# A change to a kernel

A Trainium2 kernel in raw Bass. Each change is traced through the code before it is run; then its result is given, and at the end why.

## The inputs

From the reference program:

~~~python
kernel_name = 'mk_adj_preln_d2_adj_r2_c84d4b'
_drawn_inputs = setup_inputs
def setup_inputs(seed: int=0):
    np.random.seed(seed)
    _w = jnp.asarray
    def _rec_inputs():
        import jax
        import jax.numpy as jnp
        _gk = jax.random.key(seed)
        x = -9.806e-05 + 1 * jax.random.normal(jax.random.fold_in(_gk, 1), (4096, 128), jnp.float32)
        _a = jax.random.bernoulli(jax.random.fold_in(_gk, 2), 0.00390625, (4096, 4096))
        _a = jnp.logical_or(_a, jnp.swapaxes(_a, -1, -2))
        _a = jnp.logical_or(_a, jnp.eye(4096, dtype=bool))
        _af = _a.astype(jnp.float32)
        _af = _af * jax.random.uniform(jax.random.fold_in(_gk, 3), (4096, 4096), jnp.float32, 0.05, 1)
        adj = _af
        return (x, adj)
    x, adj = _rec_inputs()
    def _L0_gnn_setup():
        import jax, jax.numpy as jnp
        import numpy as np
        def _lap_mul(A, x):
            d = 1.0 / jnp.sqrt(jnp.sum(A, axis=-1))
            return d[:, None] * (A @ (d[:, None] * x))
        key = jax.random.key(seed)
        k1, k2, k3, k4, k5, k6 = jax.random.split(key, 6)
        N, D_IN, D_OUT = (2048, 128, 128)
        x = jax.random.normal(k1, (N, D_IN), dtype=jnp.float32)
        A = jax.random.uniform(k2, (N, N), dtype=jnp.float32)
        s1 = 1.0 / np.sqrt(D_IN)
        W1 = jax.random.uniform(k3, (D_IN, D_OUT), minval=-s1, maxval=s1, dtype=jnp.float32)
        b1 = jax.random.uniform(k4, (D_OUT,), minval=-s1, maxval=s1, dtype=jnp.float32)
        W2 = jax.random.uniform(k5, (D_IN, D_OUT), minval=-s1, maxval=s1, dtype=jnp.float32)
        b2 = jax.random.uniform(k6, (D_OUT,), minval=-s1, maxval=s1, dtype=jnp.float32)
        return {'x': x, 'A': A, 'W1': W1, 'b1': b1, 'W2': W2, 'b2': b2, 'sigma': 1, 'k': 4}
    _L0_gnn_all = _L0_gnn_setup()
    _L0_gnn_in = {k: v for k, v in _L0_gnn_all.items() if k in ('W1', 'b1', 'W2', 'b2')}
    del _L0_gnn_all
    def _L1_gnn_setup():
        import jax, jax.numpy as jnp
        import numpy as np
        N = 8192
        F_IN = 128
        F_OUT = 128
        key = jax.random.key(seed)
        k1, k2, k3, k4 = jax.random.split(key, 4)
        x = jax.random.normal(k1, (N, F_IN), dtype=jnp.float32)
        adj = jax.random.uniform(k2, (N, N), dtype=jnp.float32)
        bound = 1.0 / np.sqrt(2 * F_IN)
        W = jax.random.uniform(k3, (F_OUT, 2 * F_IN), minval=-bound, maxval=bound, dtype=jnp.float32)
        b = jax.random.uniform(k4, (F_OUT,), minval=-bound, maxval=bound, dtype=jnp.float32)
        return {'x': x, 'adj': adj, 'W': W, 'b': b}
    _L1_gnn_all = _L1_gnn_setup()
    _L1_gnn_in = {k: v for k, v in _L1_gnn_all.items() if k in ('W', 'b')}
    del _L1_gnn_all
    return {'x': x, 'adj': adj, 'L0_gnn_W1': _L0_gnn_in['W1'], 'L0_gnn_b1': _L0_gnn_in['b1'], 'L0_gnn_W2': _L0_gnn_in['W2'], 'L0_gnn_b2': _L0_gnn_in['b2'], 'L1_gnn_W': _L1_gnn_in['W'], 'L1_gnn_b': _L1_gnn_in['b']}
def setup_inputs(seed=0):
    import zlib
    import numpy as np
    out = dict(_drawn_inputs(seed))
    spreads = {}
    factors = {'L0_gnn_W1': 5.883, 'L0_gnn_b1': 8.0, 'L1_gnn_b': 5.22}
    for name, (base, spread) in spreads.items():
        noise = np.random.default_rng([zlib.crc32(name.encode()), seed]).standard_normal(out[name].shape)
        drawn = base * np.exp(spread * noise) if base else spread * noise
        out[name] = jnp.asarray(drawn.astype(out[name].dtype))
    for name, factor in factors.items():
        out[name] = (out[name] * factor).astype(out[name].dtype)
    return out
~~~

## The kernel

This version passes the check below. Parts that the changes do not touch are left out, as marked.

~~~python
from contextlib import ExitStack
import concourse.bass as bass
from concourse import mybir
F32 = mybir.dt.float32
F32R = mybir.dt.float32r
U32 = mybir.dt.uint32
ACT = mybir.ActivationFunctionType
ALU = mybir.AluOpType
AX_X = mybir.AxisListType.X
N = 4096
F = 128
P = 128
QD = 4
R = 32
TILES = N // P
U = 4
GROUPS = TILES // U
# ... lines 18 to 21 left out
CHUNKS = GROUPS // CHUNK_UNITS
SLOTS = 4
TSLOTS = 4
TOPK = 4
BLK = 64
BLOCKS = N // BLK
QUADS = TILES // 4
VIA = 3
LN_EPS = 1e-5
DMA = 16
def gnn_kernel(nc, x, adj, W1, b1, W2, b2, W, b, out):
# ... lines 33 to 36 left out
    table = nc.dram_tensor("neighbour_table", (N, F), F32).ap()
# ... lines 38 to 44 left out
    with ctx:
# ... lines 46 to 57 left out
        ys = sb("ys", [P, TILES, F])
# ... lines 59 to 67 left out
        z_st = sb("z_st", [P, U, F])
# ... lines 69 to 80 left out
        part = sb("part", [P, 2, CHUNKS, U * QD])
# ... lines 82 to 94 left out
        bi8 = sb("bi8", [P, VIA, 8], U32)
# ... lines 96 to 101 left out
        ys_g = ys[:].rearrange("p (u g) f -> p g u f", g=GROUPS)
        deg_g = deg[:].rearrange("p (u g) -> p g u", g=GROUPS)
        dinv_g = dinv[:].rearrange("p (u g) -> p g u", g=GROUPS)
        idx_via = idx[:, 0:VIA * QUADS]
# ... lines 106 to 113 stand in the diff
        sq_rows_g = sq_rows[:].rearrange("p q (u g) s -> p g u q s", g=GROUPS)
        out_t_m = out_t[:].rearrange("p (u Q r) -> p Q u r", u=U, Q=QD)
        def by_block(flat):
            return flat.rearrange("p (Q u r) -> p Q u r", Q=QD, u=U)
        xs_m = [xs_g[:, g].rearrange("p u (Q r) -> p Q u r", r=R) for g in range(GROUPS)]
        stats = out_t[:, 2 * F:2 * F + TILES * 6].rearrange("p (t k) -> p t k", k=6)
        w_raw = out_t[:, 0:2 * F]
        keys = [araw[:, i].rearrange("p c k -> p (c k)") for i in range(4)]
        hw_sb = tr[:, 2:4].rearrange("p a b (c f) -> p (a b c) f", f=F)
        decode_st = z_st[:].rearrange("p u f -> p (u f)")
        VIA_ALL = QUADS * VIA
        blocks, place, key_place, beyond, step = [
            decode_st[:, i * VIA_ALL * TOPK:(i + 1) * VIA_ALL * TOPK].rearrange("p (t k) -> p t k", k=TOPK) for i in range(5)]
        step = step[:, :, 0:TOPK - 1]
        cand_f = [t_st[:, 0:2].rearrange("p k f -> p (k f)"), t_st[:, 2:4].rearrange("p k f -> p (k f)"), out_t[:, 0:TOPK * BLK]]
        cand = [c.rearrange("p (k f) -> p k f", k=TOPK) for c in cand_f]
        def wide(b):
            return b.rearrange("p q t s -> p (q t s)")
        gath = wide(zt_lo[:].bitcast(F32)).rearrange("p (i u k f) -> p i u k f", i=2, u=U, k=TOPK)
        h_hi, h_lo = [wide(b[:]).rearrange("p (t f) -> p t f", f=F) for b in (zt_hi, sq_rows)]
# ... lines 134 to 139 stand in the diff
        ring_hi = tr_r[:]
        in_araw = araw[:, SLOTS - 1].rearrange("p m k -> p (m k)").rearrange("p (j u k) -> p j u k", j=CHUNK_UNITS, u=U)
        units_t = [tr[:, i] for i in range(TSLOTS)] + [z[:, i] for z in units_z for i in range(2)]
# ... lines 143 to 145 left out
        RAW_B = SLOTS - 1
        ps = ctx.enter_context(nc.psum_tensor("ps", [P, 8, 512], F32))
        acc = [ps[:, 0], ps[:, 1]]
# ... lines 149 to 160 left out
        u_used = sem("u_used")
# ... lines 162 to 179 left out
        hw_in = sem("hw_in")
# ... lines 181 to 183 left out
        z_done = sem("z_done")
# ... lines 185 to 194 left out
        key_ev = sem("key_ev")
        max_done = sem("max_done")
        top_kept = [sem(f"top_kept{i}") for i in range(4)]
# ... lines 198 to 207 left out
        blocks_kept = sem("blocks_kept")
# ... lines 209 to 212 left out
        decode = sem("decode")
# ... lines 214 to 218 left out
        gw_ready = sem("gw_ready")
        table_out = sem("table_out")
# ... lines 221 to 230 left out
        kept = sem("kept")
        last_bias = sem("last_bias")
        dinv_done = sem("dinv_done")
        s_clipped = sem("s_clipped")
        s_summed = sem("s_summed")
        y_hi_done = sem("y_hi_done")
        y_lo_done = sem("y_lo_done")
# ... lines 238 to 249 left out
        units = units_a + units_b
        UNITS_A = len(units_a)
# ... lines 252 to 263 stand in the diff
            if g % CHUNK_UNITS:
                order_a.append((g - 1, g))
# ... lines 266 to 334 left out
        def _(sp):
            for q in range(QD):
                for g in range(GROUPS):
                    sp.dma_start(xs_g[R * q:R * q + R, g], x_v[q, g // 2, g % 2]).then_inc(x_in, DMA)
            sp.dma_start(w_raw, W).then_inc(w_in, DMA)
            sp.dma_start(w2s[:], W2).then_inc(w_in, DMA)
            sp.dma_start(w1s[:], W1).then_inc(w_in, DMA)
            sp.dma_start(bias[:], b1.partition_broadcast(P)).then_inc(bias_in, DMA)
            def keep_unit(n):
# ... lines 344 to 357 stand in the diff
                keep_unit(n)
            sp.wait_ge(z_mm, GROUPS)
            for q in range(QD):
                for g in range(GROUPS):
                    sp.dma_start(xs_g[R * q:R * q + R, g], x_v[q, g // 2, g % 2]).then_inc(x_again, DMA)
            sp.wait_ge(z_done, GROUPS)
            sp.dma_start(bias[:], b2.partition_broadcast(P)).then_inc(bias_in, DMA)
            def keys_store(quad, p):
                for c in range(4):
                    if c == 0 and not (isinstance(quad, int) and quad == 0):
                        wait_alone(sp, cand_in[p], quad * CAND)
                    wait_alone(sp, key_ev, quad * 16 + (4 * p + c + 1))
                    sp.dma_start(keys_lane[p][:, c * 1024:c * 1024 + 1024], keys[p][:, c * 1024:c * 1024 + 1024]).then_inc(keys_out[p], DMA)
            keys_store(0, 0)
            sp.wait_ge(t_used, USED1)
            for p in range(2):
                sp.wait_ge(z_out[p], GROUPS // 2 * QD * DMA)
            for i in range(len(units_t)):
                sp.wait_ge(at_out[i], STORED[i])
            for q in range(QD):
                sp.dma_start(hw_sb[R * q:R * q + R], hw_tv[q]).then_inc(hw_in, DMA)
# ... lines 379 to 383 left out
            def load_freed(p):
                for half in range(CHUNK_UNITS):
                    load_unit(0, p * CHUNK_UNITS + half)
            for p in range(VIA):
# ... lines 388 to 411 stand in the diff
            for p in range(2):
                sp.wait_ge(z_out[p], GROUPS * QD * DMA)
        @block.gpsimd
        def _(gp):
# ... lines 416 to 418 left out
            fold_v = fold[:].rearrange("p (a b) -> p a b", b=R)
            for q in range(QD):
                gp.affine_select(out=fold_v, in_=fold_v, compare_op=ALU.not_equal, fill=1.0, base=-R * q,
                                 pattern=[[0, QD], [-1, R]], channel_multiplier=1).then_inc(consts, 1)
                gp.wait_ge(consts, 2 + q)
            def read_blocks(quad, p):
                if not isinstance(quad, int):
                    wait_alone(gp, cand_used, quad * VIA + (p - 2))
                wait_alone(gp, block_places, quad * VIA + (p + 1))
                gp.tensor_scalar(block_row[:, p], bi8[:, p, 0:TOPK], lane_rows[:, 0:1], None, ALU.add).then_inc(rows_ready, 1)
                gp.tensor_copy(blocks[:, bass.ds(quad + p * QUADS, 1), :].rearrange("p o k -> p (o k)"), bi8[:, p, 0:TOPK]).then_inc(blocks_kept, 1)
                wait_alone(gp, rows_ready, quad * VIA + (p + 1))
                wait_alone(gp, keys_out[p], quad * (4 * DMA) + 4 * DMA)
                for kk in range(TOPK):
                    gp.indirect_dma_start(
                        out=cand[p][:, kk, :], out_offset=None, in_=keys_dram[p],
                        in_offset=bass.IndirectOffsetOnAxis(ap=block_row[:, p, kk:kk + 1], axis=0),
                        bounds_check=P * BLOCKS - 1).then_inc(cand_in[p], DMA)
            def keep_top(quad, p):
                it = quad + p * QUADS
                if p == VIA:
                    gp.wait_ge(max_done, quad + 1)
                else:
# ... lines 442 to 447 stand in the diff
                return gp.tensor_tensor(four, four, bias[:].unsqueeze(1).broadcast_to([P, 4, F]), ALU.add)
            gp.wait_ge(x_again, X_IN)
            gp.wait_ge(bias_in, 2 * DMA)
            for p in range(VIA):
# ... lines 452 to 485 stand in the diff
                    gp.wait_ge(gath_in[i], (g - i) * (GATHER // 2))
                src = idx_g[:, g] if isinstance(g, int) else idx_g[:, bass.ds(g, 1)].rearrange("p o u k -> p (o u) k")
                gp.tensor_copy(idx_st[:, i].rearrange("p (u k) -> p u k", u=U), src).then_inc(idx_ready, 1)
                wait_alone(gp, idx_ready, g + 1)
                for u in range(U):
                    for k in range(TOPK):
                        gp.indirect_dma_start(
# ... lines 493 to 501 stand in the diff
            gp.wait_ge(bias_in, 3 * DMA)
            for g in range(GROUPS):
                gp.wait_ge(q_done, GROUPS + g + 1)
                gp.tensor_tensor(xs_g[:, g], xs_g[:, g], bias[:].unsqueeze(1).broadcast_to([P, U, F]), ALU.add).then_inc(last_bias, 1)
        @block.scalar
        def _(act):
            def normalize(g):
                for u in range(U):
                    t = GROUPS * u + g
                    act.activation(hs[:, t], xs[:, t], ACT.Relu, bias=negmr[:, t:t + 1], scale=tmp32[:, t:t + 1]).then_inc(h_done, 1)
            n_sums = 0
            def row_sums(g, c):
# ... lines 514 to 517 left out
                for m in range(QD * U):
                    if n_sums + m >= U:
                        act.wait_ge(junk_written, n_sums + m - U + 1)
                    act.activation(junk[(m // 2) % 2][:, m % 2 * CHUNK_COLS:(m % 2 + 1) * CHUNK_COLS], araw[:, c, m], ACT.Copy,
                                   accum_out=part[:, g % 2, c, m:m + 1]).then_inc(junk_written, 1)
# ... lines 523 to 594 left out
            def stage_tile(it, par):
                dst_h = zs_hi[:, par].rearrange("p (q s) -> p q s", s=R)
                dst_l = zs_lo[:, par].rearrange("p (q s) -> p q s", s=R)
                act.activation(dst_h, zt_hi[:, :, bass.ds(it, 1), :].rearrange("p q o s -> p q (o s)"), ACT.Copy).then_inc(zs_ready, 1)
                act.activation(dst_l, zt_lo[:, :, bass.ds(it, 1), :].rearrange("p q o s -> p q (o s)"), ACT.Copy).then_inc(zs_ready, 1)
            def leave(quad, p):
                it = quad * 4 + p
                for c in range(4):
                    if c == 0 and not (isinstance(quad, int) and quad == 0):
                        if p < VIA:
                            act.wait_ge(block_maxima, quad * VIA + (p - 2))
# ... lines 606 to 609 left out
                    act.activation(keys[p][:, c * 1024:c * 1024 + 1024],
                                   ps[:, 2 * c:2 * c + 2].rearrange("p a b -> p (a b)"), ACT.Identity,
                                   bias=nsq[:, bass.ds(quad + p * QUADS, 1)], scale=2.0).then_inc(key_ev, 1)
            def leave_quad(quad, staged):
                for p in range(4):
                    leave(quad, p)
                    if p < 2:
# ... lines 617 to 626 stand in the diff
                act.activation(vals_u[:, :, cols], vals_u[:, :, cols], ACT.Exp, scale=-0.5).then_inc(s_exp, 1)
            def second_root(phase):
                act.wait_ge(deg2, phase + 1)
                act.activation(tmp_u[:, :, PHASES[phase]], tmp_u[:, :, PHASES[phase]], ACT.Sqrt).then_inc(deg2_root, 1)
            act.wait_ge(zl_done, GROUPS)
            for par in range(2):
                stage_tile(par * QUADS, par)
# ... lines 634 to 636 left out
            leave_quad(0, 4)
# ... lines 638 to 647 stand in the diff
            def evacuate(g, bank, used, turn):
                act.wait_ge(u_used, used)
                act.wait_ge(z_mm, turn)
                act.wait_ge(z_done, turn)
                act.activation(out_t_m, by_block(acc[bank]), ACT.Copy).then_inc(acc_read, 1)
            def spread_second(g):
                act.wait_ge(var_ready, g + 2)
                act.activation(tmp32[:, 0:U], tmp32[:, 0:U], ACT.Sqrt).then_inc(sd_done, 1)
            def normalize_second(g):
                act.wait_ge(kept, g + 1)
                act.wait_ge(zt_mm, g + GROUPS)
                act.wait_ge(z_done, g + GROUPS + 1)
                for u in range(U):
                    ins = act.activation(z_st[:, u], xs[:, g + GROUPS * u], ACT.Relu, bias=negmr[:, u:u + 1], scale=tmp32[:, u:u + 1])
                ins.then_inc(h2_done, 1)
                act.wait_ge(h2_done, g + 1)
                act.activation(hi_g[:, g], z_st[:], ACT.Copy).then_inc(h_hi_done, 1)
            def transposed_second(g):
                act.wait_ge(zt_mm, g + GROUPS + 1)
                act.wait_ge(q_mm, g + GROUPS)
# ... lines 668 to 693 stand in the diff
                for q in range(QD):
                    act.dma_start(out_v[q, g % 2, :, g // 2], src[R * q:R * q + R]).then_inc(z_out[g % 2], DMA)
            for g in range(GROUPS):
                for j in range(GROUPS):
                    split_high(g + GROUPS, j)
# ... lines 699 to 715 left out
        def _(v):
# ... lines 717 to 725 left out
            def unit(n, raw):
                g, j = units[n]
                before = last_before(n)
                if before is not None:
                    v.wait_ge(at_out[unit_place[n]], stores_before(unit_place[n], n))
                    v.wait_ge(t_used, used_after[before])
                src = raw.rearrange("p m (s t h) -> p h t m s", h=CHUNK_UNITS, s=R)[:, j % CHUNK_UNITS]
                v.transpose(units_t[unit_place[n]].rearrange("p t (m s) -> p t m s", s=R), src).then_inc(t_ready, 1)
# ... lines 734 to 816 left out
            for m in range(len(units_b)):
                chunk = m // CHUNK_UNITS
                raw = chunk % RAW_B
# ... lines 820 to 831 left out
            def search_blocks(quad, p):
# ... lines 833 to 842 left out
                else:
                    wait_alone(v, key_ev, quad * 16 + (4 * p + 4))
                    v.tensor_reduce(bmax[:], key_blocks, axis=AX_X, op=ALU.max).then_inc(block_maxima, 1)
                wait_alone(v, block_maxima, quad * VIA + (p + 1))
                v.max(bm8[:], bmax[:]).then_inc(best_blocks, 1)
                if not (isinstance(quad, int) and quad == 0):
                    wait_alone(v, blocks_kept, quad * VIA + (p - 2))
                wait_alone(v, best_blocks, quad * VIA + (p + 1))
                v.max_index(bi8[:, p], bm8[:], bmax[:]).then_inc(block_places, 1)
            def search(quad):
                if not (isinstance(quad, int) and quad == 0):
                    wait_alone(v, top_kept[VIA], quad * 2)
                wait_alone(v, key_ev, quad * 16 + 16)
                v.max(m8[:, VIA], keys[VIA]).then_inc(chained, 1)
                wait_alone(v, chained, quad + (count[0] + 1))
                v.max_index(i8[:, VIA], m8[:, VIA], keys[VIA]).then_inc(max_done, 1)
            def search_candidates(quad, p):
                if not isinstance(quad, int) or quad > 0:
                    wait_alone(v, top_kept[p], quad * 2)
                wait_alone(v, cand_in[p], quad * CAND + CAND)
                v.max(m8[:, p], cand_f[p]).then_inc(cand_max, 1)
# ... lines 864 to 872 stand in the diff
            def second_degree(phase):
                gs = PHASES[phase]
                v.wait_ge(s_exp, phase + 1)
                v.tensor_reduce(tmp_u[:, :, gs], vals_g[:, :, gs], axis=AX_X, op=ALU.add).then_inc(s_summed, 1)
                v.wait_ge(s_summed, phase + 1)
                v.tensor_tensor(tmp_u[:, :, gs], tmp_u[:, :, gs], deg_u[:, :, gs], ALU.add).then_inc(deg2, 1)
            def second_scale(phase):
                gs = PHASES[phase]
# ... lines 881 to 924 stand in the diff
                i = g % 2
                v.wait_ge(z_mm, g + GROUPS + 1)
                v.wait_ge(gath_in[i], g // 2 * GATHER + GATHER)
                for kk in range(TOPK):
                    for u in range(U):
                        t = GROUPS * u + g
                        own = out_t[:, u * F:u * F + F]
                        before = ps_z[:, u * F:u * F + F] if kk == 0 else own
                        ins = v.scalar_tensor_tensor(own, gath[:, i, u, kk], vals[:, t, kk:kk + 1], before, ALU.mult, ALU.add)
                    if kk < TOPK - 1:
                        ins.then_inc(chained, 1)
                        v.wait_ge(chained, g * PER_FINISH2 + base2 + kk + 1)
                ins.then_inc(gath_used, 1)
                v.wait_ge(gath_used, g + 1)
                for u in range(U):
                    t = GROUPS * u + g
                    ins = v.scalar_tensor_tensor(xs[:, t], out_t[:, u * F:u * F + F], dinv[:, t:t + 1], xs[:, t], ALU.mult, ALU.add)
                ins.then_inc(x1_done, 1)
                v.wait_ge(x1_done, g + 1)
                for u in range(U):
                    ins = v.bn_stats(out=stats4[:, u], in_=xs[:, GROUPS * u + g])
                ins.then_inc(stats_done, 1)
                v.wait_ge(stats_done, g + 1)
                for u in range(U):
                    ins = v.bn_aggr(out=mv[:, u], in_=stats4[:, u])
                ins.then_inc(aggr_done, 1)
                v.wait_ge(h2_done, g)
                v.wait_ge(aggr_done, g + 1)
                v.tensor_scalar(tmp32[:, 0:U], mv[:, 0:U, 1], LN_EPS, None, ALU.add).then_inc(var_ready, 1)
            def finish_second_b(g):
                v.wait_ge(sd_done, g + 1)
                v.reciprocal(tmp32[:, 0:U], tmp32[:, 0:U]).then_inc(rsd_done, 1)
                v.wait_ge(rsd_done, g + 1)
                v.scalar_tensor_tensor(negmr[:, 0:U], mv[:, 0:U, 0], -1.0, tmp32[:, 0:U], ALU.mult, ALU.mult).then_inc(z_done, 1)
            def finish_second_c(g):
                v.wait_ge(q_mm, g + GROUPS + 1)
                v.tensor_tensor(xs_g[:, g], ps_q.rearrange("p (u f) -> p u f", u=U), xs_g[:, g], ALU.add).then_inc(q_done, 1)
            def keep_low(g):
                v.wait_ge(h_hi_done, g + 1)
                v.tensor_tensor(lo_g[:, g], z_st[:], hi_g[:, g].bitcast(F32), ALU.subtract).then_inc(kept, 1)
            def split_low(g2, j):
                place = split_place(g2, j)
                v.wait_ge(hi_done, place + 1)
                for u in range(U) if g2 <= GROUPS else (slice(0, U),):
                    ins = v.tensor_tensor(ring_lo[:, j, u], ring[:, j, u], ring_hi[:, place % TSLOTS, u].bitcast(F32), ALU.subtract)
                ins.then_inc(lo_done, 1)
            def finish_third(g):
                v.wait_ge(z_mm, g + 2 * GROUPS + 1)
# ... lines 973 to 989 stand in the diff
                    if g == 0:
                        if j == 2:
                            finish_second_a(GROUPS - 1)
                        if j == 3:
                            finish_second_b(GROUPS - 1)
# ... lines 995 to 1003 left out
        def _(pe):
# ... lines 1005 to 1007 left out
            pe.transpose(ps_z[:, F:2 * F], w_raw[:, F:2 * F], ident[:]).then_inc(wt_mm, 1)
# ... lines 1009 to 1088 left out
            def distances(it, par):
                pe.wait_ge(zs_ready, it * 2 + 2)
                zh, zl, sq = [z[:].rearrange("p q t s -> p (q t s)") for z in (zt_hi, zt_lo, sq_rows)]
                for half in range(2):
                    for c in range(half * 4, half * 4 + 4):
                        r, cols = c % 4, slice(c * 512, c * 512 + 512)
                        if c % 2 == 0 and not (isinstance(it, int) and it < 1):
                            pe.wait_ge(key_ev, it * 4 + (c // 2 - 3))
                        pe.matmul(ps[:, c], pick[R * r:R * r + R], sq[R * r:R * r + R, cols], start=True, stop=False)
                    for c in range(half * 4, half * 4 + 4):
                        cols = slice(c * 512, c * 512 + 512)
# ... lines 1100 to 1110 left out
            def unit(g2, j, bank, hi, lo, place, ready, first, last):
                pe.wait_ge(lo_done, ready)
                for i in range(U):
                    t_hi, t_lo = ring_hi[:, place % TSLOTS, i], ring_lo[:, j, i]
                    pe.matmul(acc[bank], hi[:, i], t_lo, start=first and i == 0, stop=False)
# ... lines 1116 to 1125 stand in the diff
                pe.wait_ge(z_done, g + GROUPS)
                transposes(ps_z, lambda u: out_t[:, u * F:u * F + F]).then_inc(z_mm, 1)
            def finish_second_b(g):
                pe.wait_ge(h2_done, g + 1)
                pe.wait_ge(zt_ev, g + GROUPS)
                transposes(ps_t, lambda u: z_st[:, u]).then_inc(zt_mm, 1)
            def finish_second_c(g):
                pe.wait_ge(zt_ev, g + (GROUPS + 1))
                pe.wait_ge(q_done, g + GROUPS)
# ... lines 1135 to 1154 stand in the diff
                pe.wait_ge(z_done, g + 2 * GROUPS)
                four(ps_z, out_t[:], wn_t[:]).then_inc(z_mm, 1)
# ... lines 1157 to 1166 stand in the diff
            with pe.Fori(1, GROUPS // 2) as pair:
                for i in range(2):
                    group_second(pair * 2 + i, i, pair * 2 + (i - 1), pair * 2 + (i - 2))
# ... lines 1170 to 1176 stand in the diff
                if j == 2:
                    finish_second_c(GROUPS - 2)
                if j == 5:
                    finish_second_b(GROUPS - 1)
# ... lines 1181 to 1204 left out
~~~

## The check

Each version is built for the chip and then run in the instruction-level simulator with its race detector on. The run must end, and the outputs must be finite and agree with the reference within bounds. A version can fail by a data race, a semaphore race, a deadlock, NaN or inf, wrong values, a read of memory that it has not written, or a refusal by the build. The simulator fills memory that was never written with NaN and refuses most reads of bytes that still belong to an earlier tile. The race detector takes semaphore waits and drains, with what follows from them, as order. Queue order serves between TensorE's matmuls and transposes, except in the row-tile case below; on another engine it does not order a compute instruction's write after an earlier compute instruction's read, whatever the distance. It also counts as data races, when nothing orders them, two engines on one PSUM bank and 32-partition quadrant, reads included; two matmuls from different row tiles of one tiling mode into one bank and quadrant; and two Pool instructions in which different Q7 cores both read or both write the same 16 partitions, the cores being counted from each operand's start partition. A wait on an engine's compute instruction covers its earlier compute instructions. Most reads of SBUF or PSUM bytes last written under another tensor's name are refused, padding included.

## Change 1, to the kernel above

~~~diff
--- before.py
+++ after.py
@@ -106,8 +106,9 @@
         vals_u = vals[:].rearrange("p (u g) k -> p u (g k)", g=GROUPS)
         vals_g = vals[:].rearrange("p (u g) k -> p u g k", g=GROUPS)
         tmp_u, deg_u, dinv_u = [b[:].rearrange("p (u g) -> p u g", g=GROUPS) for b in (tmp32, deg, dinv)]
-        PHASES = (slice(0, GROUPS - 1), slice(GROUPS - 1, GROUPS))
-        ORDER2 = list(range(0, GROUPS, 2)) + list(range(1, GROUPS, 2))
+        EARLY = GROUPS - 2
+        PHASES = (slice(0, EARLY), slice(EARLY, GROUPS))
+        COLS = (slice(0, EARLY * TOPK), slice(EARLY * TOPK, GROUPS * TOPK))
         idx_g = idx[:].rearrange("p (u g) k -> p g u k", g=GROUPS)
         zt_hi_g = zt_hi[:].rearrange("p q (u g) s -> p g u q s", g=GROUPS)
         zt_lo_g = zt_lo[:].rearrange("p q (u g) s -> p g u q s", g=GROUPS)
@@ -134,6 +135,7 @@
         y_split = hs_r[:].rearrange("p (u g) f -> p g u f", g=GROUPS)
         hw_u, gw_u = [b.rearrange("p (u g) f -> p u g f", g=GROUPS) for b in (hw_sb, ys[:])]
         table_g = table.rearrange("(q u g s) f -> q u s g f", q=QD, g=GROUPS, u=U)
+        table_q = table.rearrange("(q u g s) f -> q g s u f", q=QD, g=GROUPS, u=U)
         hi_g, lo_g = [h.rearrange("p (u g) f -> p g u f", g=GROUPS) for h in (h_hi, h_lo)]
         ring = araw[:].rearrange("p a m k -> p (a m k)").rearrange("p (j u k) -> p j u k", j=GROUPS, u=U)
         ring_lo = araw_r[:]
@@ -252,12 +254,11 @@
         number = {k: n for n, k in enumerate(units)}
         unit_place = [n % UT for n in range(UNITS_A)] + [PLACES_B[m % len(PLACES_B)] for m in range(len(units_b))]
         LATE = [U <= g < GROUPS - 1 for g in range(GROUPS)]
-        def turn2(j):
-            return ORDER2.index(j)
+        WHOLE = GROUPS - TSLOTS
         def split_place(g2, j):
-            return g2 * TSLOTS + j // 2 if g2 < GROUPS else GROUPS * TSLOTS + (g2 - GROUPS) * GROUPS + j
+            return (g2 - 1) * TSLOTS + j - WHOLE if g2 < GROUPS else (GROUPS - 1) * TSLOTS + (g2 - GROUPS) * GROUPS + j
         def used_before(g2, j):
-            return (g2 - 1) * GROUPS + (turn2(j) if g2 < GROUPS else turn2(2 * j + 1) if g2 == GROUPS and j < TSLOTS else j + GROUPS - TSLOTS) + 1
+            return (g2 - 1) * GROUPS + (j if g2 < GROUPS else j + GROUPS - TSLOTS) + 1
         order_a = []
         for g in range(GROUPS):
             order_a += [(g, j) for j in range(g + 1)]
@@ -344,14 +345,14 @@
                 g, j = units[n]
                 sp.wait_ge(t_ready, n + 1)
                 sp.dma_start(at[g, j], flat(units_t[unit_place[n]])).then_inc(at_out[unit_place[n]], DMA)
-            def load_unit(g2, j, place=None):
+            def load_unit(g2, j):
                 if not isinstance(g2, int):
-                    sp.wait_ge(u_used, g2 * GROUPS + ((j if place is None else place) + 1 - GROUPS))
+                    sp.wait_ge(u_used, g2 * GROUPS + (j + 1 - GROUPS))
                     g = sp.snap(g2 % GROUPS)
                     src = at[bass.ds(g, 1), j].rearrange("o p k -> (o p) k")
                 else:
                     if g2 > 0:
-                        sp.wait_ge(u_used, g2 * GROUPS + ((j if place is None else place) + 1 - GROUPS))
+                        sp.wait_ge(u_used, g2 * GROUPS + (j + 1 - GROUPS))
                     src = at[g2 % GROUPS, j]
                 sp.dma_start(flat(ring[:, j]), src).then_inc(a_in[j], DMA)
             for n in range(len(units)):
@@ -388,24 +389,24 @@
                 sp.wait_ge(keys_out[p], QUADS * 4 * DMA)
                 sp.wait_ge(block_maxima, (QUADS - 1) * VIA + p + 1)
                 load_freed(p)
-            sp.wait_ge(gw_ready, 2)
+            sp.wait_ge(gw_ready, EARLY)
             for q in range(QD):
                 for u in range(U):
                     sp.dma_start(table_g[q, u, :, PHASES[0]], gw_u[R * q:R * q + R, u, PHASES[0]]).then_inc(table_out, DMA)
             sp.wait_ge(max_done, QUADS)
             load_freed(VIA)
-            sp.wait_ge(gw_ready, 3)
-            for q in range(QD):
-                for u in range(U):
-                    sp.dma_start(table_g[q, u, :, PHASES[1]], gw_u[R * q:R * q + R, u, PHASES[1]]).then_inc(table_out, DMA)
+            for j in range(WHOLE):
+                load_unit(1, j)
             sp.wait_ge(x_b2, QUADS - 1)
             sp.wait_ge(kept, 1)
             sp.dma_start(bias[:], b.partition_broadcast(P)).then_inc(bias_in, DMA)
-            with sp.Fori(1, GROUPS) as g2:
-                for j in ORDER2:
-                    load_unit(g2, j, turn2(j))
-            for j in ORDER2:
-                load_unit(GROUPS, j, turn2(j))
+            for j in range(WHOLE, GROUPS):
+                load_unit(1, j)
+            with sp.Fori(2, GROUPS) as g2:
+                for j in range(GROUPS):
+                    load_unit(g2, j)
+            for j in range(GROUPS):
+                load_unit(GROUPS, j)
             with sp.Fori(GROUPS + 1, 2 * GROUPS) as g2:
                 for j in range(GROUPS):
                     load_unit(g2, j)
@@ -442,6 +443,28 @@
                     gp.wait_ge(cand_used, quad * VIA + (p + 1))
                 gp.tensor_copy(vals[:, bass.ds(it, 1), :].rearrange("p o k -> p (o k)"), m8[:, p, 0:TOPK]).then_inc(top_kept[p], 1)
                 gp.tensor_copy(idx[:, bass.ds(it, 1), :].rearrange("p o k -> p (o k)"), i8[:, p, 0:TOPK]).then_inc(top_kept[p], 1)
+            n_decode = 0
+            def decoded(ins):
+                nonlocal n_decode
+                n_decode += 1
+                ins.then_inc(decode, 1)
+                gp.wait_ge(decode, n_decode)
+            def decode_places(gs):
+                n = gs.stop - gs.start
+                raw = blocks.rearrange("p (v g) k -> p v g k", g=GROUPS)[:, :, gs]
+                found = idx_via.rearrange("p (v g) k -> p v g k", g=GROUPS)[:, :, gs]
+                at_place, at_key, is_beyond, by_step = [
+                    b.rearrange("p (v g) k -> p v g k", g=GROUPS)[:, :, gs] for b in (place, key_place, beyond, step)]
+                decoded(gp.tensor_copy(at_place, found))
+                decoded(gp.tensor_scalar(raw, raw, float(BLK), None, ALU.mult))
+                decoded(gp.tensor_tensor(by_step, raw[:, :, :, 1:TOPK], raw[:, :, :, 0:TOPK - 1], ALU.subtract))
+                decoded(gp.tensor_scalar(by_step, by_step, -float(BLK), None, ALU.add))
+                decoded(gp.tensor_tensor(at_key, at_place, raw[:, :, :, 0:1].broadcast_to([P, VIA, n, TOPK]), ALU.add))
+                for i in range(1, TOPK):
+                    decoded(gp.tensor_scalar(is_beyond, at_place, float(BLK * i), None, ALU.is_ge))
+                    decoded(gp.tensor_tensor(is_beyond, is_beyond, by_step[:, :, :, i - 1:i].broadcast_to([P, VIA, n, TOPK]), ALU.mult))
+                    decoded(gp.tensor_tensor(at_key, at_key, is_beyond, ALU.add))
+                decoded(gp.tensor_copy(found, at_key))
             load_first(gp)
             def add_bias(quad):
                 four = xs[:, bass.ds(quad * 4, 4), :]
@@ -452,34 +475,13 @@
                 read_blocks(0, p)
             keep_top(0, 0)
             with gp.Fori(1, QUADS) as quad:
-                read_blocks(quad, 0)
                 for p in (3, 1, 2):
                     keep_top(quad - 1, p)
+                read_blocks(quad, 0)
                 read_blocks(quad, 1)
                 add_bias(quad - 1).then_inc(x_b2, 1)
                 read_blocks(quad, 2)
                 keep_top(quad, 0)
-            add_bias(QUADS - 1).then_inc(kept, 1)
-            for p in (3, 1, 2):
-                keep_top(QUADS - 1, p)
-            n_decode = 0
-            def decoded(ins):
-                nonlocal n_decode
-                n_decode += 1
-                ins.then_inc(decode, 1)
-                gp.wait_ge(decode, n_decode)
-            for p in range(4):
-                gp.wait_ge(top_kept[p], 2 * QUADS)
-            decoded(gp.tensor_copy(place, idx_via))
-            decoded(gp.tensor_scalar(blocks, blocks, float(BLK), None, ALU.mult))
-            decoded(gp.tensor_tensor(step, blocks[:, :, 1:TOPK], blocks[:, :, 0:TOPK - 1], ALU.subtract))
-            decoded(gp.tensor_scalar(step, step, -float(BLK), None, ALU.add))
-            decoded(gp.tensor_tensor(key_place, place, blocks[:, :, 0:1].broadcast_to([P, VIA_ALL, TOPK]), ALU.add))
-            for i in range(1, TOPK):
-                decoded(gp.tensor_scalar(beyond, place, float(BLK * i), None, ALU.is_ge))
-                decoded(gp.tensor_tensor(beyond, beyond, step[:, :, i - 1:i].broadcast_to([P, VIA_ALL, TOPK]), ALU.mult))
-                decoded(gp.tensor_tensor(key_place, key_place, beyond, ALU.add))
-            decoded(gp.tensor_copy(idx_via, key_place))
             def gather_group(g, i):
                 if not isinstance(g, int):
                     gp.wait_ge(gath_used, g - 1)
@@ -493,9 +495,19 @@
                             out=gath[:, i, u, k, :], out_offset=None, in_=table,
                             in_offset=bass.IndirectOffsetOnAxis(ap=idx_st[:, i, u * TOPK + k:u * TOPK + k + 1], axis=0),
                             bounds_check=N - 1).then_inc(gath_in[i], DMA)
-            gp.wait_ge(table_out, 2 * QD * U * DMA)
+            for p in range(4):
+                gp.wait_ge(top_kept[p], 2 * EARLY)
+            gp.wait_ge(blocks_kept, VIA * QUADS)
+            decode_places(PHASES[0])
+            add_bias(QUADS - 1).then_inc(kept, 1)
+            for p in (3, 1, 2):
+                keep_top(QUADS - 1, p)
+            gp.wait_ge(table_out, (QD * U + QD * (GROUPS - EARLY)) * DMA)
             for i in range(2):
                 gather_group(i, i)
+            for p in range(4):
+                gp.wait_ge(top_kept[p], 2 * QUADS)
+            decode_places(PHASES[1])
             with gp.Fori(1, GROUPS // 2) as pair:
                 for i in range(2):
                     gather_group(pair * 2 + i, i)
@@ -617,10 +629,12 @@
                         stage_tile(quad + (p + 2) * QUADS, p)
                     elif staged == 4:
                         stage_tile(quad + (p - 2) * QUADS + 1, p - 2)
-                    elif p == 2:
+                    if staged < 4 and p == 0:
                         similarities(0)
+                    if staged < 4 and p == 2:
+                        second_root(0)
             def similarities(phase):
-                cols = (slice(0, (GROUPS - 1) * TOPK), slice((GROUPS - 1) * TOPK, GROUPS * TOPK))[phase]
+                cols = COLS[phase]
                 act.wait_ge(s_arg, phase + 1)
                 act.activation(vals_u[:, :, cols], vals_u[:, :, cols], ACT.Sqrt).then_inc(s_root, 1)
                 act.wait_ge(s_root, phase + 1)
@@ -638,10 +652,14 @@
             with act.Fori(1, QUADS - 1) as quad:
                 leave_quad(quad, 4)
             leave_quad(QUADS - 1, 2)
-            second_root(0)
+            def table_rows(g):
+                act.wait_ge(dinv_done, 1 + g // EARLY)
+                for u in range(U):
+                    ins = act.activation(gw_u[:, u, g], hw_u[:, u, g], ACT.Copy, scale=dinv_u[:, u, g:g + 1])
+                ins.then_inc(gw_ready, 1)
             def split_high(g2, j):
                 place = split_place(g2, j)
-                if g2 > 0:
+                if g2 > 1:
                     act.wait_ge(u_used, used_before(g2, j))
                 act.wait_ge(a_in[j], g2 * DMA + DMA)
                 act.activation(ring_hi[:, place % TSLOTS], ring[:, j], ACT.Copy).then_inc(hi_done, 1)
@@ -668,26 +686,31 @@
                 act.activation(flat(t_st[:]), ps_t, ACT.Copy).then_inc(zt_ev, 1)
             def second_y_high(g):
                 act.activation(y_split[:, g], ys_g[:, g], ACT.Copy).then_inc(y_hi_done, 1)
-            act.wait_ge(gw_ready, 2)
-            for g in (1, 3, 5):
+            act.wait_ge(hw_in, QD * DMA)
+            for g in range(EARLY):
+                table_rows(g)
+            act.wait_ge(gw_ready, EARLY)
+            for g in range(WHOLE, EARLY):
                 second_y_high(g)
-            for j in (1, 3):
-                split_high(0, j)
             similarities(1)
             second_root(1)
-            act.wait_ge(gw_ready, 3)
-            second_y_high(GROUPS - 1)
-            for g in range(GROUPS):
-                for j in range(1, GROUPS, 2):
-                    if g >= 1 and j == GROUPS - 1:
+            for g in range(EARLY, GROUPS):
+                table_rows(g)
+            act.wait_ge(gw_ready, GROUPS)
+            for g in range(EARLY, GROUPS):
+                for q in range(QD):
+                    act.dma_start(table_q[q, g], gw_u[R * q:R * q + R, :, g]).then_inc(table_out, DMA)
+            for g in range(EARLY, GROUPS):
+                second_y_high(g)
+            for g in range(1, GROUPS):
+                for j in range(WHOLE, GROUPS):
+                    if j == GROUPS - 1:
                         evacuate(g - 1, (g - 1) % 2, g * GROUPS, g - 1 + GROUPS)
                         if g >= 2:
                             transposed_second(g - 2)
-                    if g >= 1 or j >= U:
-                        split_high(g, j)
-                if g >= 1:
-                    spread_second(g - 1)
-                    normalize_second(g - 1)
+                    split_high(g, j)
+                spread_second(g - 1)
+                normalize_second(g - 1)
             def store(g):
                 act.wait_ge(z_done, g + 2 * GROUPS + 1)
                 src = (z_st, t_st)[g % 2]
@@ -864,9 +887,9 @@
                 wait_alone(v, cand_max, quad * VIA + (p + 1))
                 v.max_index(i8[:, p], m8[:, p], cand_f[p]).then_inc(cand_used, 1)
             def clip(phase):
-                cols = (slice(0, (GROUPS - 1) * TOPK), slice((GROUPS - 1) * TOPK, GROUPS * TOPK))[phase]
+                cols = COLS[phase]
                 for p in range(4):
-                    v.wait_ge(top_kept[p], 2 * (QUADS - 1 + phase))
+                    v.wait_ge(top_kept[p], 2 * PHASES[phase].stop)
                 v.tensor_scalar(vals_u[:, :, cols], vals_u[:, :, cols], -1.0, 0.0, ALU.mult, ALU.max).then_inc(s_clipped, 1)
                 v.wait_ge(s_clipped, phase + 1)
                 v.tensor_scalar(vals_u[:, :, cols], vals_u[:, :, cols], 1e-10, None, ALU.add).then_inc(s_arg, 1)
@@ -881,44 +904,37 @@
                 v.wait_ge(deg2_root, phase + 1)
                 v.reciprocal(dinv_u[:, :, gs], tmp_u[:, :, gs]).then_inc(dinv_done, 1)
                 v.wait_ge(dinv_done, phase + 1)
-            def table_part(gs):
-                n = gs.stop - gs.start
-                v.tensor_tensor(gw_u[:, :, gs], hw_u[:, :, gs], dinv_u[:, :, gs].unsqueeze(3).broadcast_to([P, U, n, F]), ALU.mult)\
-                    .then_inc(gw_ready, 1)
             def second_y_low(g):
-                v.wait_ge(y_hi_done, g // 2 + 1)
-                v.tensor_tensor(y_split[:, g - 1], ys_g[:, g], y_split[:, g].bitcast(F32), ALU.subtract).then_inc(y_lo_done, 1)
+                v.wait_ge(y_hi_done, g - WHOLE + 1)
+                v.tensor_tensor(y_split[:, g - WHOLE], ys_g[:, g], y_split[:, g].bitcast(F32), ALU.subtract).then_inc(y_lo_done, 1)
             def search_quad(quad):
                 search_blocks(quad, 0)
+                if isinstance(quad, int) and quad == QUADS - 1:
+                    second_scale(0)
                 if not (isinstance(quad, int) and quad == 0):
                     search_candidates(quad - 1, 2)
                 search_blocks(quad, 1)
-                if isinstance(quad, int) and quad == QUADS - 1:
+                if isinstance(quad, int) and quad == EARLY:
                     clip(0)
                 search_blocks(quad, 2)
-                if isinstance(quad, int) and quad == QUADS - 1:
+                search_candidates(quad, 0)
+                search(quad)
+                if isinstance(quad, int) and quad == EARLY:
                     second_degree(0)
-                search_candidates(quad, 0)
-                if isinstance(quad, int) and quad == QUADS - 1:
-                    second_scale(0)
-                    v.wait_ge(hw_in, QD * DMA)
-                    table_part(slice(0, U))
-                    table_part(slice(U, GROUPS - 1))
-                search(quad)
                 search_candidates(quad, 1)
             search_quad(0)
             search_quad(1)
-            with v.Fori(2, QUADS - 1) as quad:
+            with v.Fori(2, EARLY) as quad:
                 search_quad(quad)
+            search_quad(EARLY)
             search_quad(QUADS - 1)
             search_candidates(QUADS - 1, 2)
             count[0] += QUADS
             clip(1)
-            second_y_low(1)
-            second_y_low(3)
+            for g in range(WHOLE, EARLY):
+                second_y_low(g)
             second_degree(1)
             second_scale(1)
-            table_part(PHASES[1])
             base2 = count[0]
             PER_FINISH2 = TOPK - 1
             def finish_second_a(g):
@@ -973,17 +989,16 @@
                 v.wait_ge(last_bias, g + 1)
                 v.wait_ge(z_out[g % 2], (g // 2 + GROUPS // 2) * QD * DMA)
                 v.tensor_tensor((z_st, t_st)[g % 2][:], ps_z.rearrange("p (u f) -> p u f", u=U), xs_g[:, g], ALU.add).then_inc(z_done, 1)
-            for g in range(GROUPS):
-                for j in range(1, GROUPS, 2):
-                    if g == 0 and j >= U:
-                        second_y_low(j)
+            for g in range(EARLY, GROUPS):
+                second_y_low(g)
+            for g in range(1, GROUPS):
+                for j in range(WHOLE, GROUPS):
                     split_low(g, j)
-                if g >= 1:
-                    finish_second_a(g - 1)
-                    finish_second_b(g - 1)
-                    if g >= 2:
-                        finish_second_c(g - 2)
-                    keep_low(g - 1)
+                finish_second_a(g - 1)
+                finish_second_b(g - 1)
+                if g >= 2:
+                    finish_second_c(g - 2)
+                keep_low(g - 1)
             for g in range(GROUPS):
                 for j in range(GROUPS):
                     split_low(g + GROUPS, j)
@@ -1116,10 +1131,10 @@
                     pe.matmul(acc[bank], lo[:, i], t_hi, start=False, stop=False)
                     ins = pe.matmul(acc[bank], hi[:, i], t_hi, start=False, stop=last and i == U - 1)
                 ins.then_inc(u_used, 1)
-            def whole_unit(g2, j, bank):
+            def whole_unit(g2, j, bank, last=False):
                 pe.wait_ge(a_in[j], g2 * DMA + DMA)
                 for i in range(U):
-                    ins = pe.matmul(acc[bank], ys[:, i * GROUPS + j], ring[:, j, i], start=j == 0 and i == 0, stop=False)
+                    ins = pe.matmul(acc[bank], ys[:, i * GROUPS + j], ring[:, j, i], start=j == 0 and i == 0, stop=last and i == U - 1)
                 ins.then_inc(u_used, 1)
             def finish_second_a(g):
                 pe.wait_ge(acc_read, g + (2 * GROUPS - 1))
@@ -1135,20 +1150,21 @@
                 four(ps_q, flat(t_st[:]), ws_t[:]).then_inc(q_mm, 1)
             def group_second(g, i, prev, before):
                 pe.wait_ge(acc_read, g + (2 * GROUPS - 3))
-                for j in ORDER2:
-                    if j % 2:
-                        if isinstance(g, int) and g == 0:
-                            pe.wait_ge(y_lo_done, j // 2 + 1)
-                        unit(g, j, i, y_split[:, j], y_split[:, j - 1], j // 2, g * TSLOTS + (j // 2 + 1), False, j == ORDER2[-1])
+                for j in range(GROUPS):
+                    if isinstance(g, int) and g == 0:
+                        pe.wait_ge(gw_ready, j + 1)
+                        whole_unit(g, j, i, j == GROUPS - 1)
+                    elif j < WHOLE:
+                        whole_unit(g, j, i)
                     else:
-                        if isinstance(g, int) and g == 0:
-                            pe.wait_ge(gw_ready, j // U + 1)
-                        whole_unit(g, j, i)
-                    if j == ORDER2[0] and before is not None:
+                        if isinstance(g, int) and g == 1:
+                            pe.wait_ge(y_lo_done, j - WHOLE + 1)
+                        unit(g, j, i, y_split[:, j], y_split[:, j - WHOLE], j - WHOLE, g * TSLOTS + (j - GROUPS + 1), False, j == GROUPS - 1)
+                    if j == 0 and before is not None:
                         finish_second_b(before)
-                    if j == ORDER2[1] and prev is not None:
+                    if j == 1 and prev is not None:
                         finish_second_a(prev)
-                    if j == ORDER2[2] and before is not None:
+                    if j == 2 and before is not None:
                         finish_second_c(before)
             def finish_third(g):
                 pe.wait_ge(acc_read, g + (3 * GROUPS - 1))
@@ -1157,10 +1173,10 @@
             def group_third(g, i, prev):
                 pe.wait_ge(acc_read, g + (3 * GROUPS - 3))
                 for j in range(GROUPS):
-                    unit(g + GROUPS, j, i, hi_g[:, j], lo_g[:, j], j, g * GROUPS + (GROUPS * TSLOTS + j + 1), j == 0, j == GROUPS - 1)
+                    unit(g + GROUPS, j, i, hi_g[:, j], lo_g[:, j], j, g * GROUPS + ((GROUPS - 1) * TSLOTS + j + 1), j == 0, j == GROUPS - 1)
                     if prev is not None and j == 0:
                         finish_third(prev)
-            pe.wait_ge(key_ev, 4 * TILES)
+            pe.wait_ge(key_ev, 4 * TILES - 2)
             pe.wait_ge(wt_ev, 2)
             group_second(0, 0, None, None)
             group_second(1, 1, 0, None)
@@ -1170,7 +1186,7 @@
             pe.wait_ge(acc_read, 3 * GROUPS - 3)
             for j in range(GROUPS):
                 pe.wait_ge(kept, j + 2)
-                unit(GROUPS, j, 0, hi_g[:, j], lo_g[:, j], j, GROUPS * TSLOTS + j + 1, j == 0, j == GROUPS - 1)
+                unit(GROUPS, j, 0, hi_g[:, j], lo_g[:, j], j, (GROUPS - 1) * TSLOTS + j + 1, j == 0, j == GROUPS - 1)
                 if j == 0:
                     finish_second_b(GROUPS - 2)
                     finish_second_a(GROUPS - 1)
~~~

### Trace

1. Hunks in order.
 - EARLY = 6; PHASES become groups 0-5 and 6-7; COLS slices `vals`; `table_q` is a second view of the table.
 - WHOLE = 4; `split_place` and `used_before` are renumbered (slots of `ring_hi`, counts of `u_used`).
 - SP: `load_unit` loses `place`; table stores of phase 1 leave SP; loads of group 1 are split 4 + 4.
 - Pool: decoding becomes `decode_places(gs)`, run twice over z_st views and `idx`; `read_blocks(quad, 0)` moves after three `keep_top`; the second decode comes after two gathers.
 - ACT: `similarities(0)` and `second_root(0)` move; `table_rows` writes `ys`; ACT stores phase 1; splits start at group 1.
 - V: `clip`, `second_degree` and `second_scale` move; `table_part` is gone; `second_y_low` is renumbered.
 - PE: group 0 is all whole units, later groups 4 whole + 4 split; `key_ev` wait is 126.

2. Slot numbers. `split_place(1, 4)` = 0 and `split_place(7, 7)` = 27, while `split_place(8, 0)` = 28. `used_before(2, 4)` = 8 + 4 + 1 = 13, which is group 1's unit j = 4, the earlier user of slot 0. `used_before(8, 0)` = 56 + 4 + 1 = 61, group 7's j = 4. `used_before(8, 4)` = 65, group 8's j = 0. PE's `ready` for (1, 4) is 4 + (4 - 8 + 1) = 1, and for group 8, j = 0 it is 29. All counts agree.

3. Is `hw_sb` (tr slots 2 and 3) overwritten by `split_high(1, 6)` while `table_rows(7)` reads it? ACT itself has passed `act.wait_ge(gw_ready, GROUPS)` before any split, so these reads are complete.

4. Does the moved phase 0 deadlock? `clip(0)` in `search_quad(6)` needs `top_kept` at 12, so Pool's `keep_top(5, 2)`, which needs `cand_used` at 18. That comes from `search_candidates(5, 2)`, issued just before `search_blocks(6, 1)` and so before the clip. `second_degree(0)` needs `s_exp`, from ACT after `leave(7, 0)`, whose printed wait is `block_maxima` 19, already reached. `second_root(0)` follows `leave(7, 2)` (wait 21, reached in `search_quad(6)`). `second_scale(0)` in `search_quad(7)` waits only on that root. On the Pool side `read_blocks(6, 0)` after `keep_top(5, 2)` is needed by V no earlier than `search_candidates(6, 0)`. No cycle appears; lines 606 to 609 are not shown.

5. Does writing group 6 or 7 of `vals` collide with phase 0? Columns 0-23 per u are groups 0-5; tiles with g = 6 or 7 take columns 24-31. They are disjoint.

6. Table stores. Phase 0 is 16 DMAs on SP after `gw_ready` 6. Phase 1 is 4 * 2 = 8 DMAs on ACT after `gw_ready` 8. The Pool wait is (16 + 4 * 2) * 16 = 384, the full total. `table_q[q, g]` has shape s, u, f = 32, 4, 128, matching the source `gw_u[R * q:R * q + R, :, g]`.

7. SP order. `load_unit(1, 0..3)` waits `u_used` 1..4, which PE reaches with `gw_ready` 1..4 and group 0's loads, all issued before. The bias load still waits `x_b2` 7 and `kept` 1, so `add_bias(7)` has ended. ACT's and Pool's later waits do not feed this prefix.

8. PE's wait of 126 leaves two evacuations of banks 4-7 open, but the first unit also waits `gw_ready` 1, which ACT raises after all of `leave(7, 3)`. Bank accesses are ordered by that.

9. `y` halves: high parts are made in the order 4, 5, 6, 7, so `second_y_low(g)` waiting `g - WHOLE + 1` matches; PE's `y_lo_done` 1..4 matches too. Lows go to places 0-3 of `y_split`, which no high occupies.

10. `decode_places` itself. Operands are views with three free dimensions, and each step waits on `decode`. `top_kept` 12 covers groups 0-5 and `blocks_kept` 24 covers every block write. Phase 1 waits `top_kept` 16. The values come out as before.

11. Who else uses the decode bytes? `decode_st = z_st[:].rearrange(...)`: `blocks`, `place`, `key_place`, `beyond` and `step` fill 5 * 96 = 480 of z_st's 512 floats. ACT's `normalize_second(0)` writes `z_st[:, u]` for u = 0..3, all 512. In the old order every decode preceded every gather, so the gather behind `z_done` also ordered z_st. Now Pool runs `gather_group(0, 0)`, `gather_group(1, 1)` and only then `decode_places(PHASES[1])`.

12. Is `normalize_second(0)` still ordered after that second decode? Its waits are `kept` 1, `zt_mm` 8 and `z_done` 9.
 - `kept` 1 comes from `add_bias(QUADS - 1)`, ahead of the gathers.
 - `zt_mm` 8 is reached in the first layer.
 - `z_done` 9 comes from V's `finish_second_b(0)`, after `finish_second_a(0)`, which waits `z_mm` 9 and `gath_in[0]` for group 0 only. Those gathers are issued before the second decode.
 - `z_mm` 9 comes from PE's transposes after `acc_read` and group 0, hence `gw_ready` 8, hence `clip(1)` and `top_kept` 16. Those `keep_top` also precede the second decode.
 - `sd_done` and `var_ready` are between V and ACT only; the split units rest on SP loads, which wait for `x_b2`, `kept` and `u_used`.
 No printed wait outside Pool is on `decode`, and nothing Pool signals after the second decode (gathers of group 2 onward) is needed for group 0.

13. So ACT's write to z_st and Pool's reads and writes of groups 6-7 in the same floats are unordered. In real time Pool is likely to finish first, since the normalize follows PE work, so the values may well come out right. Between two engines the detector takes only waits and drains, with what follows from them, as order, so likely timing does not close the pair.

14. Other z_st users, such as PE's `transposes(ps_t, lambda u: z_st[:, u])`, follow the normalize and add nothing new.

15. Weighing: loops, counts, slots and shapes hold, and no deadlock is found. The one fault is the second decode's scratch in z_st against `normalize_second(0)`, present on every schedule as missing order. The forecast is a data race.

Verdict before the run: it fails with a data race (chance of passing: 8 in 100).

### Result

The version failed with a data race.

~~~text
RaceCondition: Single-core race (core 0)
WRITE(z_st) without proper synchronization with prior op WRITE(z_st) which is Pool instruction #980, but this WRITE is only synchronized with Pool instructions through #946.
Prior Instruction I-1787 :  PL TensorCopy wait:S[top_kept3]>=16 out=[dt.float32@z_st_set+120:[[512, 128], [32, 3], [1, 8]]] in=[dt.uint32@idx_set+24:[[128, 128], [32, 3], [1, 8]]]  update:S[decode]++1
Current Instruction I-3262 : ACT Activation wait:S[z_done]>=9 out=[dt.float32@z_st_set:[[512, 128], [1, 128]]] in=[dt.float32@xs_set:[[4096, 128], [1, 128]], dt.float32@negmr_set:[[32, 128], [1, 1]], dt.float32@tmp32_set:[[32, 128], [1, 1]], 0] func=ActivationFunctionType.Relu 
~~~

## Trying a fix

Steps 11 to 13 found this. Pool #980 is the first copy of `decode_places(PHASES[1])`: `z_st_set+120` is `place` (96) plus column 24, group 6. ACT I-3262, `normalize_second(0)`, holds `z_done` 9 and knows Pool only through #946. It needs a wait on all 30 `decode` counts.

~~~diff
--- before.py
+++ after.py
@@ -674,4 +674,5 @@
             def normalize_second(g):
                 act.wait_ge(kept, g + 1)
+                act.wait_ge(decode, 2 * (6 + 3 * (TOPK - 1)))
                 act.wait_ge(zt_mm, g + GROUPS)
                 act.wait_ge(z_done, g + GROUPS + 1)
~~~

Each decode makes 6 + 3 * 3 = 15 counted steps, so 30 covers the last scratch access before ACT writes `z_st`. The second decode needs `table_out` 384 and `top_kept` 16, both reached before this wait, so no cycle forms, and the two early gathers stay ahead of it. Later `z_st` users follow `h2_done`. The remaining risk is a fault in later groups or left-out lines that this race hid; it weighs little. Chance of passing: 84 in 100.

The patched version passed the check.

The run confirms that the wait for `decode` 30 closes the race and that no fault hidden behind it fails the check; the patched version was not run on a chip. This cures the fault. It gives up the overlap of ACT's first normalize with Pool's second decode, while both early gathers stay ahead. Moving the second `decode_places` before the gathers would order it too, but give up that part of the change.

## Why change 1 failed

The rule, from the check as stated: only waits and drains, with what follows from them, order two engines. Before the change all decoding preceded the gathers, so the gather behind `z_done` carried its order to ACT.

A chip is exposed too: the Trainium skill's architecture page says engines run in parallel and unsynchronized access to the same memory is a real hazard. Either the decoded indices or the normalized rows could be spoiled.

The trace in hindsight. Steps 11 and 12 decided it, by the true cause. Step 11's "fill" is loose: the five buffers are laid out over 480 of the 512 floats, but `step` is cut to three of its four columns, so the decodes touch 456. Recounted: `table_out` 384, `top_kept` 12 and 16, `key_ev` 126 of 128 all hold. Step 4 rested partly on lines 606 to 609, left out, and step 12's `zt_mm` 8 on unseen first-layer code. Step 13's "Pool is likely to finish first" was a guess: Pool still has group 1's 16 gathers to issue before the decode. The patched version's pass settles, for the simulator, the doubts on deadlock, slots, stores and `y` halves, whose lines it keeps.

To carry over. When work on scratch shared with a later buffer is moved behind an instruction whose completion carried its order to another engine, retrace the next writer's waits to see whether any still covers the moved work.
